# A change to a kernel

A Trainium2 kernel in raw Bass for eight cores. Each change is traced through the code before it is run; then its result is given, and at the end why.

## The inputs

The reference program's inputs, by name, type and shape, before any split over the cores:

~~~text
L0_attn_hidden_states: float32 [4, 4096, 1024]
L0_attn_Wqkv_kernel: float32 [1024, 3072]
L0_attn_Wqkv_bias: float32 [3072]
L0_attn_Wo_kernel: float32 [1024, 1024]
L0_attn_Wo_bias: float32 [1024]
L0_attn_rope_cache: float32 [256, 32, 2]
L0_ffn_W_r: float32 [1024, 1024]
L0_ffn_W_k: float32 [1024, 1024]
L0_ffn_W_v: float32 [1024, 1024]
L0_ffn_mu_r: float32 [1024]
L0_ffn_mu_k: float32 [1024]
~~~

## The kernel

This version passes the check below. Parts that the changes do not touch are left out, as marked.

~~~python
import numpy as np
import ml_dtypes
import concourse.bass as bass
import concourse.mybir as mybir
from concourse.bass_utils import run_bass_kernel_spmd
from contextlib import ExitStack
F32 = mybir.dt.float32
F16 = mybir.dt.float16
BF16 = mybir.dt.bfloat16
AF = mybir.ActivationFunctionType
ALU = mybir.AluOpType
AX = mybir.AxisListType
AP = bass.AP
NH, HD, DM = 16, 64, 1024
NT = 18
FIRST, LAST = 2, 17
GROUPS = {1: [[0, 1], [2, 3, 4, 5], [6, 7, 8, 9], [10, 11, 12, 13], [14, 15, 16, 17]],
          3: [[2, 3], [4, 5, 6, 7], [8, 9, 10, 11], [12, 13, 14, 15], [16, 17]]}
BLOCKS = {1: ["k0", "r0", "k1", "v0", "r1", "v1", "k2", "r2", "v2", "k3", "r3", "v3", "k4", "r4", "v4"],
          3: ["k0", "r0", "v0", "k1", "r1", "v1", "k2", "r2", "v2", "k3", "r3", "v3", "k4", "r4", "v4"]}
PAIRS = {st: [(g, tl[2 * i:2 * i + 2], 256 * i) for g, tl in enumerate(GROUPS[st]) for i in range(len(tl) // 2)]
         for st in GROUPS}
PAIRS_TO = {st: [sum(1 for p in PAIRS[st] if p[0] <= g) for g in range(len(GROUPS[st]))] for st in GROUPS}
XPAR = {1: 0, 3: 1}
def units_of_ffn():
    order, kind_no = {}, {}
    for st in GROUPS:
        n, kn = 0, {"k": 0, "r": 0, "v": 0}
        for b in BLOCKS[st]:
            kind, g = b[0], int(b[1:])
            subs = range(8) if kind == "k" else [(i, js) for i in range(len(GROUPS[st][g])) for js in range(2)]
            for s in subs:
                order[st, kind, g, s] = n
                kind_no[st, kind, g, s] = kn[kind]
                n += 1
                kn[kind] += 1
        for kind in "krv":
            kind_no[st, kind, "all"] = kn[kind]
    return order, kind_no
UN, UK = units_of_ffn()
ORDER_KIND = {st: [None] * sum(1 for key in UN if key[0] == st) for st in GROUPS}
for _key, _n in UN.items():
    ORDER_KIND[_key[0]][_n] = (_key[1], UK[_key])
LN_LIST = [(1, t) for t in range(NT)] + [(2, t) for t in range(8)] + [(2, "H")] + [(2, t) for t in range(8, NT)]
LN_LIST += [(3, t) for t in range(FIRST, LAST + 1)]
LN = {key: n for n, key in enumerate(LN_LIST)}
PE_TRANSPOSED = 6
def tp_of(key):
    n = LN[key]
    if n < PE_TRANSPOSED:
        return "tev", n + 1
    return f"tp{n % 2}", 16 * ((n - PE_TRANSPOSED) // 2 + 1)
def slot(ph, t):
    return t % 8 if ph == 1 else (t + 2) % 8
def slot_counts(plan):
    count, at = [0] * 8, {}
    for ph, t in plan:
        count[slot(ph, t)] += 16
        at[ph, t] = count[slot(ph, t)]
    return at
BY_POOL = [(2, t) for t in range(NT)] + [(3, t) for t in range(FIRST, FIRST + 8)]
LD = slot_counts([(1, t) for t in range(NT)] + [(3, t) for t in range(FIRST + 8, LAST + 1)])
LD.update(slot_counts(BY_POOL))
STO = slot_counts([(1, t) for t in range(NT)] + [(3, t) for t in range(FIRST, LAST + 1)])
STO.update(slot_counts([(2, t) for t in range(FIRST, LAST + 1)]))
def ld_sem(ph, t):
    return f"{'ldg' if (ph, t) in BY_POOL else 'ld'}{slot(ph, t)}"
def sto_sem(ph, t):
    return f"{'stg' if ph == 2 else 'sto'}{slot(ph, t)}"
STEPS = 22
# ... lines 71 to 96 left out
def kv_slot(t):
    return 5 if t == 1 else t % 5
def window(i):
    return [0, 1, 2] if i == 1 else [i - 1, i, i + 1 if i < LAST else 1]
SLOT_R, SLOT_K, SLOT_V, SLOT_Q2, SLOT_K2 = 0, 1, 2, 3, 4
SLOT_V2, SLOT_O2 = SLOT_K, SLOT_R
SLOTS = {1: dict(k=SLOT_K, r=SLOT_R, v=SLOT_V), 3: dict(k=SLOT_K2, r=SLOT_Q2, v=SLOT_V)}
def build_nc():
    nc = bass.Bass("TRN2", target_bir_lowering=False)
    dt = nc.dram_tensor
    x0_d = dt("x0", [NT * 128, DM], F32, kind="ExternalInput").ap()
    wqkv_d = dt("wqkv", [DM, 3 * DM], F32, kind="ExternalInput").ap()
    wqkvb_d = dt("wqkvb", [1, 3 * DM], F32, kind="ExternalInput").ap()
    bvt_d = dt("bvt", [128, 8], F32, kind="ExternalInput").ap()
    wo_d = dt("wo", [DM, DM], F32, kind="ExternalInput").ap()
    wob_d = dt("wob", [1, DM], F32, kind="ExternalInput").ap()
    wr_d = dt("wr", [DM, DM], F32, kind="ExternalInput").ap()
    wk_d = dt("wk", [DM, DM], F32, kind="ExternalInput").ap()
    wv_d = dt("wv", [DM, DM], F32, kind="ExternalInput").ap()
    mu_d = dt("mu", [128, 16], F32, kind="ExternalInput").ap()
    cs_d = dt("cs", [128, 2, 3, 64], F32, kind="ExternalInput").ap()
    ident_d = dt("identx", [128, 128], F16, kind="ExternalInput").ap()
    gates_d = dt("gates", [128, 3, 256], BF16, kind="ExternalInput").ap()
    bsel_d = dt("bsel", [128, 1], F32, kind="ExternalInput").ap()
    out_d = dt("out", [16 * 128, DM], F32, kind="ExternalOutput").ap()
    xscr = dt("xscr", [NT * 128, DM], F32).ap()
    nscr = dt("nscr", [NT + 1, 256], F32).ap()
    st = ExitStack()
    sb = lambda n, s, d: st.enter_context(nc.sbuf_tensor(n, s, d))
    xs_sb = sb("xs_sb", [128, 8, DM], F32)
    w_sb = sb("w_sb", [128, 5, 8, DM], F16)
    ln_tm = sb("ln_tm", [128, 2, DM], F16)
    ident = sb("ident", [128, 128], F16)
    row0 = sb("row0", [128, 128], F16)
    gates_sb = sb("gates_sb", [128, 3, 256], BF16)
    mu_sb = sb("mu_sb", [128, 16], F32)
    negmu = sb("negmu", [128, 16], F32)
    bsel_sb = sb("bsel_sb", [128, 1], F32)
    bns = sb("bns", [128, 2, 12], F32)
    mv = sb("mv", [128, 4, 4], F32)
    consts = sb("consts", [128, 2], F32)
    hcol = sb("hcol", [128, 8], F16)
    knq = sb("knq", [128, NT + 1, 2], F32)
    nall = sb("nall", [128, 128, 2], F32)
    kq = sb("kq", [128, NT + 1, 2], F32)
    cb = sb("cb", [128, NT], F32)
    cbt = sb("cbt", [128, 2], F32)
    nrm = sb("nrm", [128, NH], F32)
    zs = sb("zs", [128, 2, 4], F32)
    rt = sb("rt", [128, 2, 3, 64], F16)
    ffn, att = {}, {}
    FFN_TILES = [("lnf", [128, 2, 8, 272], F16), ("d_fm", [128, 8, 256], F16),
                 ("xk1", [128, 8, 512], F16), ("xr1", [128, 8, 512], F16),
                 ("kf1", [128, 8, 512], F16), ("xk0", [128, 8, 512], F16), ("xr0", [128, 8, 512], F16),
                 ("kf0", [128, 8, 512], F16), ("th", [128, 4, DM], F32), ("t_sb", [128, 2, 512], F32)]
    ATT_TILES = [("ln2fm", [128, 2, 8, 128], F16), ("k_tm", [128, DM], F16), ("q_tm", [128, DM], F16),
                 ("krot", [128, DM], F16), ("qrot", [128, 2 * DM], F16), ("t1", [128, DM], F16),
# ... lines 154 to 159 left out
    with ExitStack() as s1:
        for n, s, d in FFN_TILES:
            ffn[n] = s1.enter_context(nc.sbuf_tensor(n, s, d))
    with ExitStack() as s2:
        for n, s, d in ATT_TILES:
            att[n] = s2.enter_context(nc.sbuf_tensor(n, s, d))
    pj = st.enter_context(nc.psum_tensor("pj", [128, 2, 512], F32))
    pv = st.enter_context(nc.psum_tensor("pv", [128, 2, 512], F32))
    sc = st.enter_context(nc.psum_tensor("sc", [128, 2, 1024], F32))
    def bank(st_, n):
        b = (n + (2 if st_ == 3 else 0)) % 8
        if b < 2:
            return pj[:, b, :]
        if b < 4:
            return pv[:, b - 2, :]
        return sc[:, (b - 4) // 2, 512 * (b % 2):512 * (b % 2) + 512]
    names = ["cst", "idn", "wk0", "wk1", "wr0", "wr1", "wv", "wq", "wka", "wva", "wo", "w3k", "w3r", "gb", "gc", "tpe", "tev",
             "tp0", "tp1", "stt", "rs", "ap", "dve", "pl", "pre", "hc"]
    names += [f"{n}{i}" for n in ("ld", "sto", "ldg", "stg") for i in range(8)]
    for stg in (1, 3):
        names += [f"{n}_{stg}" for n in ("pc", "mxk", "mxr", "mk", "mr", "mv", "ek", "er", "sq", "ev", "rd")]
    names += ["mu", "ea", "eo", "kb", "qb", "rk", "rq", "sqk", "sqq", "one", "kn", "qn", "nw", "nr", "kq", "cb", "zero",
              "tk", "tq", "ta", "score", "exp", "gate", "pvd", "nm"]
    S = {n: st.enter_context(nc.semaphore(n)) for n in names}
    xtile = lambda ph, t: xs_sb[:, slot(ph, t), :]
    xkb = [ffn["xk0"], ffn["xk1"]]
    xrb = [ffn["xr0"], ffn["xr1"]]
    kfb = [ffn["kf0"], ffn["kf1"]]
    lnf, d_fm, th, t_sb = ffn["lnf"], ffn["d_fm"], ffn["th"], ffn["t_sb"]
    def gpsimd_program(g):
        own = [0]
        def step(inst):
            own[0] += 1
            return inst.then_inc(S["pl"], 1)
        def weights(sl, src, cols, sem, lo=0, n=DM):
            g.dma_start(w_sb[:, sl, :, lo:lo + n],
                        AP(src.tensor, cols + lo, [[src.shape[1], 128], [128 * src.shape[1], 8], [1, n]])
                        ).then_inc(S[sem], 16)
        def rstd(n):
            s = n % 4
            g.wait_ge(S["stt"], n + 1)
            step(g.tensor_scalar(mv[:, s, 2:3], mv[:, s, 1:2], 1e-5, None, ALU.add))
            g.wait_ge(S["pl"], own[0])
            g.tensor_tensor(mv[:, s, 3:4], mv[:, s, 2:3], consts[:, 0:1], ALU.pow).then_inc(S["rs"], 1)
        def chunk(sl, src, cols, c, sem):
            g.dma_start(w_sb[:, sl, c, :], AP(src.tensor, c * 128 * src.shape[1] + cols, [[src.shape[1], 128], [1, DM]])
                        ).then_inc(S[sem], 16)
        def load(ph, t):
            src = xscr[t * 128:(t + 1) * 128, :]
            g.dma_start(xtile(ph, t), src).then_inc(S[ld_sem(ph, t)], 16)
        g.wait_ge(S["ld0"], 16)
        g.wait_ge(S["ld1"], 16)
        weights(SLOT_K, wk_d, 0, "wk0", 0, 512)
        g.wait_ge(S["pre"], 1)
        for n in range(2):
            rstd(n)
        weights(SLOT_K, wk_d, 0, "wk1", 512, 512)
        weights(SLOT_R, wr_d, 0, "wr0", 0, 512)
        weights(SLOT_R, wr_d, 0, "wr1", 512, 512)
        for n in range(2, 4):
            rstd(n)
        weights(SLOT_V, wv_d, 0, "wv")
        for n in range(4, 6):
            rstd(n)
        done = 0
        for gr in (2, 3, 4):
            for t in GROUPS[1][gr]:
                rstd(LN[1, t])
            g.wait_ge(S["pc_1"], PAIRS_TO[1][gr])
            upto = {2: 5, 3: 10, 4: 16}[gr]
            for c in range(done, upto):
                if c < 8:
                    chunk(SLOT_K2, wqkv_d, DM, c, "wka")
                else:
                    chunk(SLOT_Q2, wqkv_d, 0, c - 8, "wq")
            done = upto
        for t in range(4):
            g.wait_ge(S[sto_sem(1, t + 10)], STO[1, t + 10])
            g.wait_ge(S[sto_sem(1, t)], STO[1, t])
            load(2, t)
        for t in range(2):
            rstd(LN[2, t])
        g.wait_ge(S["mxr_1"], len(PAIRS[1]))
        g.dma_start(att["bqk"][:, :], AP(wqkvb_d.tensor, 0, [[0, 128], [1, 2 * DM]])).then_inc(S["gb"], 16)
        g.wait_ge(S["mk_1"], UK[1, "k", "all"])
        weights(SLOT_V2, wqkv_d, 2 * DM, "wva")
        g.wait_ge(S["mr_1"], UK[1, "r", "all"])
        g.wait_ge(S["rd_1"], UK[1, "v", "all"])
        g.dma_start(att["bo_in"][:, :], wob_d).then_inc(S["gc"], 16)
        g.dma_start(att["bvt_sb"][:, :], bvt_d).then_inc(S["gc"], 16)
        for t in range(4, 8):
            g.wait_ge(S[sto_sem(1, t + 10)], STO[1, t + 10])
            g.wait_ge(S[sto_sem(1, t)], STO[1, t])
            load(2, t)
        def stabiliser(i):
            a, b, c = window(i)
            g.wait_ge(S["kq"], i + 2)
            step(g.tensor_scalar(cbt[:, 0:1], kq[:, a, 0:1], kq[:, b, 0:1], kq[:, c, 0:1], ALU.max, ALU.max))
            g.wait_ge(S["pl"], own[0])
            step(g.tensor_tensor(cbt[:, 1:2], cbt[:, 0:1], kq[:, i + 1, 1:2], ALU.mult))
            g.wait_ge(S["pl"], own[0])
            step(g.tensor_tensor(cbt[:, 0:1], cbt[:, 1:2], consts[:, 1:2], ALU.pow))
            g.wait_ge(S["pl"], own[0])
            g.tensor_scalar(cb[:, i:i + 1], cbt[:, 0:1], -0.125, None, ALU.mult).then_inc(S["cb"], 1)
        def w3_chunk(c):
            if c < 8:
                chunk(SLOT_K2, wk_d, 0, c, "w3k")
            else:
                chunk(SLOT_Q2, wr_d, 0, c - 8, "w3r")
        for t in range(STEPS):
            if t >= 1 and t + 1 < NT:
                rstd(LN[2, t + 1])
            if FIRST <= t - 5 <= LAST:
                j = t - 5
                g.wait_ge(S["eo"], EO[t - 1, "o", 1])
                g.dma_start(xscr[j * 128:(j + 1) * 128, :], xtile(2, j)).then_inc(S[sto_sem(2, j)], 16)
            if t < 4:
                for c in (2 * t, 2 * t + 1):
                    chunk(SLOT_O2, wo_d, 0, c, "wo")
            if t == 4:
                g.wait_ge(S["ap"], LN[2, 0] + 1)
                load(2, 8)
            if t == 18:
# ... lines 283 to 296 left out
            if t == 6:
                rstd(LN[2, "H"])
                g.wait_ge(S["ap"], LN[2, "H"] + 1)
                load(2, 9)
            if t == LAST:
# ... lines 302 to 311 left out
        g.wait_ge(S["eo"], EO[21, "o", 1])
        g.dma_start(xscr[LAST * 128:(LAST + 1) * 128, :], xtile(2, LAST)).then_inc(S[sto_sem(2, LAST)], 16)
        g.wait_ge(S[sto_sem(2, LAST)], STO[2, LAST])
        g.wait_ge(S[sto_sem(2, 9)], STO[2, 9])
        load(3, 9)
        for u in range(6, LAST + 1):
            rstd(LN[3, u])
        for sn in ("wk0", "wk1", "wr0", "wr1", "wv", "wva"):
            g.wait_ge(S[sn], 16)
        for sn in ("wq", "wka", "wo", "w3k", "w3r"):
            g.wait_ge(S[sn], 128)
    def sync_program(y):
        def load(ph, t):
            src = x0_d if ph == 1 else xscr
            y.dma_start(xtile(ph, t), src[t * 128:(t + 1) * 128, :]).then_inc(S[ld_sem(ph, t)], 16)
        def ffn_transpose(stg, t):
            p = next(i for i, pr in enumerate(PAIRS[stg]) if t in pr[1])
            o = 16 + 128 * PAIRS[stg][p][1].index(t)
            y.wait_ge(S["ap"], LN[stg, t] + 1)
            if p >= 2:
                y.wait_ge(S[f"mxr_{stg}"], p - 1)
                y.wait_ge(S[f"pc_{stg}"], p)
            y.dma_start(lnf[:, p % 2, :, o:o + 128], ln_tm[:, LN[stg, t] % 2, :], transpose=True
                        ).then_inc(S[tp_of((stg, t))[0]], 16)
        def ffn_store(stg, t):
            g = next(i for i, tl in enumerate(GROUPS[stg]) if t in tl)
            y.wait_ge(S[f"rd_{stg}"], UK[stg, "v", g, (GROUPS[stg][g].index(t), 1)] + 1)
            dst = xscr[t * 128:(t + 1) * 128, :] if stg == 1 else out_d[(t - FIRST) * 128:(t - FIRST + 1) * 128, :]
            y.dma_start(dst, xtile(stg, t)).then_inc(S[sto_sem(stg, t)], 16)
        def load_after_store(ph, t):
            y.wait_ge(S[sto_sem(ph, t - 8)], STO[ph, t - 8])
            if ph == 3:
                y.wait_ge(S[sto_sem(2, t)], STO[2, t])
            load(ph, t)
        def ffn_sync(stg):
            for g in range(len(GROUPS[stg])):
                for t in GROUPS[stg][g]:
                    ffn_store(stg, t)
                for t in GROUPS[stg][g]:
                    if t + 8 <= LAST:
                        load_after_store(stg, t + 8)
                if g + 2 < len(GROUPS[stg]):
                    for t in GROUPS[stg][g + 2]:
                        ffn_transpose(stg, t)
                if stg == 1 and g == 3:
                    for t in range(2):
                        y.wait_ge(S["ap"], LN[2, t] + 1)
                        if t == 0:
                            y.wait_ge(S["mxr_1"], len(PAIRS[1]))
                        y.dma_start(att["ln2fm"][:, t % 2, :, :], ln_tm[:, LN[2, t] % 2, :], transpose=True
                                    ).then_inc(S[tp_of((2, t))[0]], 16)
        ffn_sync(1)
        for t in range(STEPS):
            if 1 <= t <= NT + 1:
                y.wait_ge(S["nw"], 16 * t)
                if t >= 2:
                    y.wait_ge(S["kq"], t - 1)
                y.dma_start(nall[:, :, :], AP(nscr.tensor, 256 * (t - 1), [[0, 128], [2, 128], [1, 2]])
                            ).then_inc(S["nr"], 16)
            if t >= 1 and t + 1 < NT:
                y.wait_ge(S["ap"], LN[2, t + 1] + 1)
                y.wait_ge(S["mu"], U2[t - 1, "v", 1] + 1)
                y.dma_start(att["ln2fm"][:, (t + 1) % 2, :, :], ln_tm[:, LN[2, t + 1] % 2, :], transpose=True
                            ).then_inc(S[tp_of((2, t + 1))[0]], 16)
            if 1 <= t - 4 <= LAST:
# ... lines 377 to 400 left out
            if t == 6:
                y.wait_ge(S["ap"], LN[2, "H"] + 1)
                y.dma_start(att["hfm"][:, :, :], ln_tm[:, LN[2, "H"] % 2, :], transpose=True
                            ).then_inc(S[tp_of((2, "H"))[0]], 16)
            if t in (18, 19):
# ... lines 406 to 412 left out
            ffn_transpose(3, t)
        ffn_sync(3)
        for t in range(LAST - 7, LAST + 1):
            y.wait_ge(S[sto_sem(3, t)], STO[3, t])
    def transposed(a, t):
        p = t // 2
        a.wait_ge(S["tpe"], t + 1)
        if p == 2:
            a.wait_ge(S["mxr_1"], 1)
            a.wait_ge(S["pc_1"], 2)
        a.activation(lnf[:, p % 2, :, 16 + 128 * (t % 2):144 + 128 * (t % 2)],
                     sc[:, t % 2, :].rearrange("p (c n) -> p c n", c=8), AF.Copy).then_inc(S["tev"], 1)
    def ffn_act(a, stg):
        for b in BLOCKS[stg]:
            kind, g = b[0], int(b[1:])
            n = 128 * len(GROUPS[stg][g])
            if stg == 1 and b == "k0":
                for t in range(4):
                    transposed(a, t)
            if stg == 1 and b == "r0":
                for t in range(4, PE_TRANSPOSED):
                    transposed(a, t)
            if kind == "k":
                kf = kfb[g % 2]
                for j in range(8):
                    u = UK[stg, "k", g, j]
                    a.wait_ge(S[f"mk_{stg}"], u + 1)
                    if j == 0 and g >= 2:
                        m = len(GROUPS[stg][g - 2]) - 1
                        a.wait_ge(S[f"mv_{stg}"], UK[stg, "v", g - 2, (m, 1)] + 1)
                    a.activation(kf[:, j, 0:n], bank(stg, UN[stg, "k", g, j])[:, 0:n], AF.Relu
                                 ).then_inc(S[f"ek_{stg}"], 1)
                    if j >= 2 and j % 2 == 0:
                        a.wait_ge(S[f"ek_{stg}"], u)
                        a.activation(kf[:, j - 2:j, 0:n], kf[:, j - 2:j, 0:n], AF.Square
                                     ).then_inc(S[f"sq_{stg}"], 1)
                a.wait_ge(S[f"ek_{stg}"], UK[stg, "k", g, 7] + 1)
                a.activation(kf[:, 6:8, 0:n], kf[:, 6:8, 0:n], AF.Square).then_inc(S[f"sq_{stg}"], 1)
            elif kind == "r":
                for i in range(len(GROUPS[stg][g])):
                    for js in range(2):
                        a.wait_ge(S[f"mr_{stg}"], UK[stg, "r", g, (i, js)] + 1)
                        if g >= 1 and i == 0 and js == 0:
                            m = len(GROUPS[stg][g - 1]) - 1
                            a.wait_ge(S[f"ev_{stg}"], UK[stg, "v", g - 1, (m, 1)] + 1)
                        a.activation(th[:, i, 512 * js:512 * (js + 1)], bank(stg, UN[stg, "r", g, (i, js)]),
                                     AF.Tanh, scale=0.5).then_inc(S[f"er_{stg}"], 1)
    def scalar_program(a):
        def load(t):
            a.dma_start(xtile(1, t), x0_d[t * 128:(t + 1) * 128, :]).then_inc(S[ld_sem(1, t)], 16)
        load(0)
        load(1)
        a.dma_start(ident[:, :], ident_d).then_inc(S["idn"], 16)
        load(2)
        load(3)
        for o, i in ((mu_sb[:, :], mu_d), (bsel_sb[:, :], bsel_d), (gates_sb[:, :, :], gates_d)):
            a.dma_start(o, i).then_inc(S["cst"], 16)
        a.dma_start(t_sb[:, 0, 0:384], cs_d.rearrange("p a b d -> p (a b d)")).then_inc(S["cst"], 16)
        for t in range(4, 8):
            load(t)
        ffn_act(a, 1)
        for t in range(STEPS):
            i = t - 3
            for n in range(8):
                if 1 <= i <= LAST:
                    p = 8 * (i - 1) + n
                    a.wait_ge(S["score"], p + 1)
                    if n == 0:
                        a.wait_ge(S["cb"], i)
                    if p >= 4:
                        a.wait_ge(S["pvd"], p - 3)
                    a.activation(att["probs"][:, p % 4, :], sc[:, p % 2, 0:768], AF.Exp,
                                 bias=cb[:, i:i + 1], scale=0.125).then_inc(S["exp"], 1)
                un = units_of_step(t)
                u = un[n] if n < len(un) else None
                if u is not None and u[0] in "kqv":
                    name, js = u
                    key = (t, name, js)
                    src = pj[:, U2[key] % 2, :]
                    a.wait_ge(S["mu"], U2[key] + 1)
                    if name == "k":
                        if t >= 1:
                            a.wait_ge(S["rk"], t)
                            a.wait_ge(S["sqk"], t)
                        dst = att["k_tm"][:, 512 * js:512 * (js + 1)]
                    elif name == "q":
                        if t >= 2:
                            a.wait_ge(S["rq"], t - 1)
                            a.wait_ge(S["sqq"], t - 1)
                        dst = att["q_tm"][:, 512 * js:512 * (js + 1)]
                    else:
                        if t == 0:
                            a.wait_ge(S["zero"], 1)
                        if t >= 5:
                            a.wait_ge(S["pvd"], 8 * (t - 4))
                        dst = AP(att["vaug"], kv_slot(t) * NH * 65 + 65 * 8 * js, [[6 * NH * 65, 128], [65, 8], [1, 64]])
                    a.activation(dst, src, AF.Copy).then_inc(S["ea"], 1)
                if n == 3 and t < NT:
                    a.wait_ge(S["kb"], t + 1)
                    if t >= 2:
                        a.wait_ge(S["qn"], t - 1)
                    a.activation(att["sqn"][:, :], att["k_tm"][:, :], AF.Square).then_inc(S["sqk"], 1)
                if n == 5 and 1 <= t < NT:
                    a.wait_ge(S["qb"], t)
                    a.wait_ge(S["kn"], t + 1)
                    a.activation(att["sqn"][:, :], att["q_tm"][:, :], AF.Square).then_inc(S["sqq"], 1)
        ffn_act(a, 3)
    own = [0]
    def step(inst):
        own[0] += 1
        return inst.then_inc(S["dve"], 1)
    def stats(v, key):
        n = LN[key]
        ph, t = key
        if t == "H":
            v.wait_ge(S["eo"], EO[5, "o", 1])
            x = xtile(2, 1)
        else:
            v.wait_ge(S[ld_sem(ph, t)], LD[ph, t])
            x = xtile(ph, t)
        for h in range(2):
            step(v.bn_stats(bns[:, n % 2, 6 * h:6 * h + 6], x[:, 512 * h:512 * (h + 1)]))
        v.wait_ge(S["dve"], own[0])
        v.bn_aggr(mv[:, n % 4, 0:2], bns[:, n % 2, :]).then_inc(S["stt"], 1)
    def apply(v, key):
        n = LN[key]
        x = xtile(2, 1) if key[1] == "H" else xtile(*key)
        v.wait_ge(S["rs"], n + 1)
        if n >= 2:
            sem, val = tp_of(LN_LIST[n - 2])
            v.wait_ge(S[sem], val)
        v.tensor_scalar(ln_tm[:, n % 2, :], x, mv[:, n % 4, 0:1], mv[:, n % 4, 3:4], ALU.subtract, ALU.mult
                        ).then_inc(S["ap"], 1)
    def mix_delta(v, stg, p):
        g, tl, o = PAIRS[stg][p]
        b = p % 2
        col = AP(lnf, b * 8 * 272 + 15, [[2 * 8 * 272, 128], [272, 8], [1, 1]])
        end = AP(lnf, (1 - b) * 8 * 272 + 271, [[2 * 8 * 272, 128], [272, 8], [1, 1]])
        for t in tl:
            sem, val = tp_of((stg, t))
            v.wait_ge(S[sem], val)
        if stg == 1 and p == 0:
            v.memset(col, 0.0).then_inc(S["pc_1"], 1)
        elif stg == 3 and p == 0:
            v.wait_ge(S["hc"], 1)
            v.tensor_copy(col, AP(hcol, 0, [[8, 128], [1, 8], [1, 1]])).then_inc(S["pc_3"], 1)
        elif tl[0] == FIRST:
            v.wait_ge(S["cst"], 64)
            v.tensor_scalar(col, end, bsel_sb[:, 0:1], None, ALU.mult).then_inc(S[f"pc_{stg}"], 1)
        else:
            v.tensor_copy(col, end).then_inc(S[f"pc_{stg}"], 1)
        v.wait_ge(S[f"pc_{stg}"], p + 1)
        step(v.tensor_tensor(d_fm[:, :, :], lnf[:, b, :, 16:272], lnf[:, b, :, 15:271], ALU.subtract))
    def mix_part(v, stg, p, which, lo, hi):
        g, tl, o = PAIRS[stg][p]
        b = p % 2
        dst = (xkb if which == "k" else xrb)[(g + XPAR[stg]) % 2]
        moff = 8 if which == "k" else 0
        if lo == 0:
            v.wait_ge(S["dve"], own[0])
            if g >= 2:
                last = 7 if which == "k" else (len(GROUPS[stg][g - 2]) - 1, 1)
                v.wait_ge(S[f"m{which}_{stg}"], UK[stg, which, g - 2, last] + 1)
        for c in range(lo, hi):
            inst = v.scalar_tensor_tensor(dst[:, c, o:o + 256], d_fm[:, c, :], negmu[:, moff + c:moff + c + 1],
                                          lnf[:, b, c, 16:272], ALU.mult, ALU.add)
        if hi == 8:
            inst.then_inc(S[f"mx{which}_{stg}"], 1)
    def mix(v, stg, p):
        mix_delta(v, stg, p)
        mix_part(v, stg, p, "k", 0, 8)
        mix_part(v, stg, p, "r", 0, 8)
    def norm_pair(v, stg, a, b):
        stats(v, (stg, a))
        stats(v, (stg, b))
        apply(v, (stg, a))
        apply(v, (stg, b))
    def v_block(v, stg, g):
        n = len(GROUPS[stg][g])
        def residual(i, js):
            u = UK[stg, "v", g, (i, js)]
            x = xtile(stg, GROUPS[stg][g][i])[:, 512 * js:512 * (js + 1)]
            v.wait_ge(S[f"ev_{stg}"], u + 1)
            v.scalar_tensor_tensor(x, t_sb[:, u % 2, :], 0.25, x, ALU.mult, ALU.add).then_inc(S[f"rd_{stg}"], 1)
        before = None
        for i in range(n):
            for js in range(2):
                u = UK[stg, "v", g, (i, js)]
                v.wait_ge(S[f"er_{stg}"], UK[stg, "r", g, (i, js)] + 1)
                v.wait_ge(S[f"mv_{stg}"], u + 1)
                if u >= 2:
                    v.wait_ge(S[f"rd_{stg}"], u - 1)
                v.scalar_tensor_tensor(t_sb[:, u % 2, :], th[:, i, 512 * js:512 * (js + 1)], 1.0,
                                       bank(stg, UN[stg, "v", g, (i, js)]), ALU.add, ALU.mult
                                       ).then_inc(S[f"ev_{stg}"], 1)
                if before is not None:
                    residual(*before)
                before = (i, js)
        residual(*before)
    def ffn_groups(v, stg):
        G = GROUPS[stg]
        for g in range(len(G)):
            v_block(v, stg, g)
            if g + 2 < len(G):
                tl = G[g + 2]
                for i in range(0, len(tl), 2):
                    norm_pair(v, stg, tl[i], tl[i + 1])
                for i in range(len(tl) // 2):
                    mix(v, stg, PAIRS_TO[stg][g + 1] + i)
            if stg == 1 and g == 3:
                norm_pair(v, 2, 0, 1)
    def vector_program(v):
        v.memset(consts[:, 0:1], -0.5)
        v.memset(knq[:, :, :], 0.0)
        v.memset(row0[:, :], 0.0).then_inc(S["one"], 1)
        v.wait_ge(S["one"], 1)
        v.memset(row0[0:1, :], 1.0)
        v.memset(consts[:, 1:2], 0.5).then_inc(S["pre"], 1)
        norm_pair(v, 1, 0, 1)
        norm_pair(v, 1, 2, 3)
        v.wait_ge(S["cst"], 64)
        step(v.tensor_scalar(negmu[:, :], mu_sb[:, :], 1.0, None, ALU.subtract))
        v.tensor_copy(rt[:, 0, :, :], AP(t_sb, 0, [[1024, 128], [64, 3], [1, 64]]))
        v.tensor_scalar(rt[:, 1, :, 0:32], AP(t_sb, 192, [[1024, 128], [64, 3], [1, 32]]), -1.0, None, ALU.mult)
        step(v.tensor_copy(rt[:, 1, :, 32:64], AP(t_sb, 224, [[1024, 128], [64, 3], [1, 32]])))
        mix(v, 1, 0)
        norm_pair(v, 1, 4, 5)
        mix(v, 1, 1)
        mix(v, 1, 2)
        ffn_groups(v, 1)
        v.wait_ge(S["mr_1"], UK[1, "r", "all"])
        v.wait_ge(S["mk_1"], UK[1, "k", "all"])
        v.memset(att["qrot"][:, :], 0.0)
        v.memset(att["bo16"][:, :], 0.0)
        v.memset(AP(att["vaug"], 64, [[6 * NH * 65, 128], [65, 6 * NH], [1, 1]]), 1.0).then_inc(S["zero"], 1)
        def gate(i, n):
            p = 8 * (i - 1) + n
            gi = 1 if i == FIRST else (2 if i == LAST else 0)
            edge = AP(att["probs"], (p % 4) * 768, [[4 * 768, 128], [512, 2], [128, 2], [1, 128]])
            msk = AP(gates_sb, gi * 256, [[768, 128], [128, 2], [0, 2], [1, 128]])
            v.wait_ge(S["exp"], p + 1)
            v.tensor_tensor(edge, edge, msk, ALU.mult).then_inc(S["gate"], 1)
        def norm(i, r):
            q = 4 * (i - 1) + r
            src = lambda off, w: AP(pv, (q % 2) * 512 + off, [[1024, 128], [65, 4], [1, w]])
            v.wait_ge(S["pvd"], 8 * (i - 1) + 2 * r + 2)
            step(v.tensor_scalar(zs[:, 0, :], src(64, 1), 1e-30, None, ALU.max))
            v.wait_ge(S["dve"], own[0])
            step(v.reciprocal(zs[:, 1, :], zs[:, 0, :]))
            v.wait_ge(S["dve"], own[0])
            if r == 0 and i >= 3:
                v.wait_ge(S["ta"], 16 * (i - 2))
            v.tensor_tensor(AP(att["attn_tm"], (i % 2) * DM + 256 * r, [[2 * DM, 128], [64, 4], [1, 64]]), src(0, 64),
                            AP(zs, 4, [[8, 128], [1, 4], [0, 64]]), ALU.mult).then_inc(S["nm"], 1)
        heads = lambda tl, off: AP(tl, off, [[DM, 128], [128, 8], [64, 2], [1, 64]])
        swapped = lambda tl: AP(tl, 32, [[DM, 128], [64, 16], [-32, 2], [1, 32]])
        halves = lambda tl: AP(tl, 0, [[DM, 128], [64, 16], [32, 2], [1, 32]])
        def rope_products(t, src):
            par = 2 if t == 1 else t % 2
            step(v.tensor_tensor(heads(att["t1"], 0), heads(src, 0),
                                 AP(rt, par * 64, [[384, 128], [0, 8], [0, 2], [1, 64]]), ALU.mult))
            step(v.tensor_tensor(halves(att["t2"]), swapped(src),
                                 AP(rt, 192 + par * 64, [[384, 128], [0, 16], [32, 2], [1, 32]]), ALU.mult))
        def k_bias(t):
            v.wait_ge(S["ea"], EA[t, "k", 1])
            if t == 0:
                v.wait_ge(S["gb"], 16)
            v.tensor_tensor(att["k_tm"][:, :], att["k_tm"][:, :], att["bqk"][:, DM:2 * DM], ALU.add
                            ).then_inc(S["kb"], 1)
        def k_rope_a(t):
            v.wait_ge(S["kb"], t + 1)
            rope_products(t, att["k_tm"])
        def k_rope_b(t):
            v.wait_ge(S["dve"], own[0])
            if t >= 1:
                v.wait_ge(S["tk"], 16 * t)
            v.tensor_tensor(att["krot"][:, :], att["t1"][:, :], att["t2"][:, :], ALU.add).then_inc(S["rk"], 1)
        def q_bias(t):
            v.wait_ge(S["ea"], EA[t, "q", 1])
            v.tensor_tensor(att["q_tm"][:, :], att["q_tm"][:, :], att["bqk"][:, 0:DM], ALU.add
                            ).then_inc(S["qb"], 1)
        def q_rope_a(t):
            v.wait_ge(S["qb"], t)
            rope_products(t, att["q_tm"])
        def q_rope_b(t):
            v.wait_ge(S["dve"], own[0])
            if t >= 2:
                v.wait_ge(S["tq"], 16 * (t - 1))
            v.tensor_tensor(AP(att["qrot"], 0, [[2 * DM, 128], [256, 8], [192, 2], [1, 64]]),
                            heads(att["t1"], 0), heads(att["t2"], 0), ALU.add).then_inc(S["rq"], 1)
        def max_norm(src, dst, sem, ready, val):
            v.wait_ge(S[ready], val)
            step(v.tensor_reduce(nrm[:, :], src[:, :].rearrange("p (h d) -> p h d", h=NH), AX.X, ALU.add))
            v.wait_ge(S["dve"], own[0])
            v.tensor_reduce(dst, nrm[:, :], AX.X, ALU.max).then_inc(S[sem], 1)
        def spread_norms(t):
            v.wait_ge(S["nr"], 16 * (t + 1))
            v.tensor_reduce(kq[:, t, :], nall[:, :, :].rearrange("p k b -> p b k"), AX.X, ALU.max
                            ).then_inc(S["kq"], 1)
        def out_half(t, js):
            h = slice(512 * js, 512 * (js + 1))
            if t == 4:
                v.wait_ge(S["gc"], 32)
                v.wait_ge(S["mu"], U2[t, "b", js] + 1)
                v.tensor_tensor(att["bo16"][0:1, h], pj[0:1, U2[t, "b", js] % 2, :], att["bo_in"][:, h], ALU.add
                                ).then_inc(S["eo"], 1)
            elif 1 <= t - 4 <= LAST:
                x = xtile(2, t - 4)[:, h]
                v.wait_ge(S["mu"], U2[t, "o", js] + 1)
                v.tensor_tensor(x, pj[:, U2[t, "o", js] % 2, :], x, ALU.add).then_inc(S["eo"], 1)
        def attended(i):
            return 1 <= i <= LAST
        for t in range(STEPS):
# ... lines 726 to 795 left out
            if t == 6:
                stats(v, (2, "H"))
                apply(v, (2, "H"))
            if t == 7:
                sem, val = tp_of((2, "H"))
                v.wait_ge(S[sem], val)
                v.tensor_scalar(AP(hcol, 0, [[8, 128], [1, 8], [1, 1]]),
                                AP(att["hfm"], 127, [[8 * 128, 128], [128, 8], [1, 1]]),
                                bsel_sb[:, 0:1], None, ALU.mult).then_inc(S["hc"], 1)
        out_half(21, 1)
        mix_part(v, 3, 1, "k", 0, 8)
        norm_pair(v, 3, 6, 7)
        mix_part(v, 3, 1, "r", 0, 8)
        mix(v, 3, 2)
        ffn_groups(v, 3)
    def transpose(t, i):
        t.wait_ge(S["ap"], i + 1)
        if i == 0:
            t.wait_ge(S["idn"], 16)
        if i >= 2:
            t.wait_ge(S["tev"], i - 1)
        for c in range(8):
            last = t.matmul(sc[:, i % 2, 128 * c:128 * (c + 1)], ln_tm[:, i % 2, 128 * c:128 * (c + 1)], ident[:, :],
                            start=True, stop=True)
        last.then_inc(S["tpe"], 1)
    def ffn_pe(t, stg):
        W = SLOTS[stg]
        for b in BLOCKS[stg]:
            kind, g = b[0], int(b[1:])
            tl = GROUPS[stg][g]
            n = 128 * len(tl)
            xp = (g + XPAR[stg]) % 2
            subs = range(8) if kind == "k" else [(i, js) for i in range(len(tl)) for js in range(2)]
            if stg == 1 and b == "k0":
                for i in range(4):
                    transpose(t, i)
            if stg == 1 and b == "r0":
                t.wait_ge(S["ek_1"], 8)
                for i in range(4, PE_TRANSPOSED):
                    transpose(t, i)
            for s in subs:
                u = UN[stg, kind, g, s]
                first = s in (0, (0, 0))
                if kind == "k" and first:
                    t.wait_ge(S[f"mxk_{stg}"], PAIRS_TO[stg][g])
                if kind == "r" and first:
                    t.wait_ge(S[f"mxr_{stg}"], PAIRS_TO[stg][g])
                if kind == "v" and first:
                    t.wait_ge(S[f"sq_{stg}"], 4 * (g + 1))
                if g == 0 and stg == 1 and kind == "k" and s in (0, 4):
                    t.wait_ge(S["wk0" if s == 0 else "wk1"], 16)
                if g == 0 and stg == 1 and kind == "r" and s in ((0, 0), (0, 1)):
                    t.wait_ge(S["wr0" if s == (0, 0) else "wr1"], 16)
                if g == 0 and stg == 1 and kind == "v" and first:
                    t.wait_ge(S["wv"], 16)
                if g == 0 and stg == 3 and kind in "kr" and first:
                    t.wait_ge(S["w3k" if kind == "k" else "w3r"], 128)
                if stg == 1 and 4 <= u < 8:
                    t.wait_ge(S["tev"], 4)
                if stg == 1 and 12 <= u < 16:
                    t.wait_ge(S["tev"], PE_TRANSPOSED)
                if u >= 8:
                    kind8, no8 = ORDER_KIND[stg][u - 8]
                    t.wait_ge(S[f"e{kind8}_{stg}"], no8 + 1)
                elif stg == 3:
                    t.wait_ge(S["exp"], 8 * LAST)
                    t.wait_ge(S["nm"], 4 * LAST)
                    if u >= 6:
                        t.wait_ge(S["eo"], EO[21, "o", u - 6])
                ps = bank(stg, u)
                for c in range(8):
                    if kind == "k":
                        last = t.matmul(ps[:, 0:n], w_sb[:, W["k"], c, 128 * s:128 * (s + 1)], xkb[xp][:, c, 0:n],
                                        start=(c == 0), stop=(c == 7))
                    else:
                        i, js = s
                        src = xrb[xp] if kind == "r" else kfb[g % 2]
                        last = t.matmul(ps, src[:, c, 128 * i:128 * (i + 1)],
                                        w_sb[:, W[kind], c, 512 * js:512 * (js + 1)],
                                        start=(c == 0), stop=(c == 7))
                last.then_inc(S[f"m{kind}_{stg}"], 1)
    def tensor_program(t):
        ffn_pe(t, 1)
        def scores(i, n):
            p = 8 * (i - 1) + n
            if n == 0:
                t.wait_ge(S["tk"], 16 * min(i + 2, NT))
                t.wait_ge(S["tq"], 16 * i)
            if p >= 2:
                t.wait_ge(S["exp"], p - 1)
            for ci, w in enumerate(window(i)):
                last = t.matmul(sc[:, p % 2, 256 * ci:256 * (ci + 1)], att["kT"][:, kv_slot(w), n, :],
                                att["qT"][:, i % 4, 2 * n:2 * n + 2, :], start=True, stop=True)
            last.then_inc(S["score"], 1)
# ... lines 890 to 905 left out
        def unit(s, name, js):
# ... lines 907 to 922 left out
            if u < 2:
                t.wait_ge(S["ev_1"], UK[1, "v", "all"])
            elif U2_LIST[u - 2][1] in "bo":
                t.wait_ge(S["eo"], EO[U2_LIST[u - 2]])
# ... lines 927 to 957 left out
        def _(t):
            tensor_program(t)
        @block.vector
        def _(v):
            vector_program(v)
        @block.scalar
        def _(a):
            scalar_program(a)
        @block.gpsimd
        def _(g):
            gpsimd_program(g)
        @block.sync
        def _(y):
            sync_program(y)
# ... lines 972 to 982 left out
    wv = np.ascontiguousarray(inputs["L0_ffn_W_v"], dtype=np.float32).T.copy()
# ... lines 984 to 1001 left out
    for core in range(8):
# ... lines 1003 to 1021 left out
_NC_CACHE = None
def kernel(**inputs):
    global _NC_CACHE
    in_maps = host_prep(inputs)
    if _NC_CACHE is None:
        _NC_CACHE = build_nc()
    res = run_bass_kernel_spmd(_NC_CACHE, in_maps, core_ids=list(range(8)))
    out = np.empty((4, 4096, DM), np.float32)
    for core in range(8):
        b, h = core // 2, core % 2
        out[b, h * 2048:(h + 1) * 2048] = res.results[core]["out"]
    return out
~~~

## The check

Each version is built for the chip and then run in the instruction-level simulator with its race detector on. The run must end, and the outputs must be finite and agree with the reference within bounds. A version can fail by a data race, a semaphore race, a deadlock, NaN or inf, wrong values, a read of memory that it has not written, or a refusal by the build. The simulator fills memory that was never written with NaN and refuses most reads of bytes that still belong to an earlier tile. The race detector takes semaphore waits and drains, with what follows from them, as order. Queue order serves between TensorE's matmuls and transposes, except in the row-tile case below; on another engine it does not order a compute instruction's write after an earlier compute instruction's read, whatever the distance. It also counts as data races, when nothing orders them, two engines on one PSUM bank and 32-partition quadrant, reads included; two matmuls from different row tiles of one tiling mode into one bank and quadrant; and two Pool instructions in which different Q7 cores both read or both write the same 16 partitions, the cores being counted from each operand's start partition. A wait on an engine's compute instruction covers its earlier compute instructions. Most reads of SBUF or PSUM bytes last written under another tensor's name are refused, padding included.

## Change 1, to the kernel above

~~~diff
--- before.py
+++ after.py
@@ -16,19 +16,27 @@
 FIRST, LAST = 2, 17
 GROUPS = {1: [[0, 1], [2, 3, 4, 5], [6, 7, 8, 9], [10, 11, 12, 13], [14, 15, 16, 17]],
           3: [[2, 3], [4, 5, 6, 7], [8, 9, 10, 11], [12, 13, 14, 15], [16, 17]]}
-BLOCKS = {1: ["k0", "r0", "k1", "v0", "r1", "v1", "k2", "r2", "v2", "k3", "r3", "v3", "k4", "r4", "v4"],
+BLOCKS = {1: ["k0", "k1", "r0", "r1a", "v0", "r1b", "v1", "k2", "r2", "v2", "k3", "r3", "v3", "k4", "r4", "v4"],
           3: ["k0", "r0", "v0", "k1", "r1", "v1", "k2", "r2", "v2", "k3", "r3", "v3", "k4", "r4", "v4"]}
 PAIRS = {st: [(g, tl[2 * i:2 * i + 2], 256 * i) for g, tl in enumerate(GROUPS[st]) for i in range(len(tl) // 2)]
          for st in GROUPS}
 PAIRS_TO = {st: [sum(1 for p in PAIRS[st] if p[0] <= g) for g in range(len(GROUPS[st]))] for st in GROUPS}
 XPAR = {1: 0, 3: 1}
+def block_of(stg, b):
+    kind, g = b[0], int(b[1])
+    n = len(GROUPS[stg][g])
+    if kind == "k":
+        return kind, g, list(range(8))
+    lo, hi = {"": (0, n), "a": (0, n // 2), "b": (n // 2, n)}[b[2:]]
+    return kind, g, [(i, js) for i in range(lo, hi) for js in range(2)]
+def th_slot(stg, g, i):
+    return (i + 2) % 4 if stg == 1 and g == 1 else i
 def units_of_ffn():
     order, kind_no = {}, {}
     for st in GROUPS:
         n, kn = 0, {"k": 0, "r": 0, "v": 0}
         for b in BLOCKS[st]:
-            kind, g = b[0], int(b[1:])
-            subs = range(8) if kind == "k" else [(i, js) for i in range(len(GROUPS[st][g])) for js in range(2)]
+            kind, g, subs = block_of(st, b)
             for s in subs:
                 order[st, kind, g, s] = n
                 kind_no[st, kind, g, s] = kn[kind]
@@ -132,6 +140,7 @@
     mu_sb = sb("mu_sb", [128, 16], F32)
     negmu = sb("negmu", [128, 16], F32)
     bsel_sb = sb("bsel_sb", [128, 1], F32)
+    nmr = sb("nmr", [128, PE_TRANSPOSED], F32)
     bns = sb("bns", [128, 2, 12], F32)
     mv = sb("mv", [128, 4, 4], F32)
     consts = sb("consts", [128, 2], F32)
@@ -200,7 +209,13 @@
             g.wait_ge(S["stt"], n + 1)
             step(g.tensor_scalar(mv[:, s, 2:3], mv[:, s, 1:2], 1e-5, None, ALU.add))
             g.wait_ge(S["pl"], own[0])
-            g.tensor_tensor(mv[:, s, 3:4], mv[:, s, 2:3], consts[:, 0:1], ALU.pow).then_inc(S["rs"], 1)
+            if n < PE_TRANSPOSED:
+                step(g.tensor_tensor(mv[:, s, 3:4], mv[:, s, 2:3], consts[:, 0:1], ALU.pow))
+                g.wait_ge(S["pl"], own[0])
+                g.tensor_scalar(nmr[:, n:n + 1], mv[:, s, 0:1], mv[:, s, 3:4], -1.0, ALU.mult, ALU.mult
+                                ).then_inc(S["rs"], 1)
+            else:
+                g.tensor_tensor(mv[:, s, 3:4], mv[:, s, 2:3], consts[:, 0:1], ALU.pow).then_inc(S["rs"], 1)
         def chunk(sl, src, cols, c, sem):
             g.dma_start(w_sb[:, sl, c, :], AP(src.tensor, c * 128 * src.shape[1] + cols, [[src.shape[1], 128], [1, DM]])
                         ).then_inc(S[sem], 16)
@@ -214,13 +229,13 @@
         for n in range(2):
             rstd(n)
         weights(SLOT_K, wk_d, 0, "wk1", 512, 512)
-        weights(SLOT_R, wr_d, 0, "wr0", 0, 512)
-        weights(SLOT_R, wr_d, 0, "wr1", 512, 512)
         for n in range(2, 4):
             rstd(n)
-        weights(SLOT_V, wv_d, 0, "wv")
+        weights(SLOT_R, wr_d, 0, "wr0", 0, 512)
         for n in range(4, 6):
             rstd(n)
+        weights(SLOT_R, wr_d, 0, "wr1", 512, 512)
+        weights(SLOT_V, wv_d, 0, "wv")
         done = 0
         for gr in (2, 3, 4):
             for t in GROUPS[1][gr]:
@@ -329,7 +344,7 @@
             o = 16 + 128 * PAIRS[stg][p][1].index(t)
             y.wait_ge(S["ap"], LN[stg, t] + 1)
             if p >= 2:
-                y.wait_ge(S[f"mxr_{stg}"], p - 1)
+                y.wait_ge(S[f"mxr_{stg}"], 3 if stg == 1 and p == 3 else p - 1)
                 y.wait_ge(S[f"pc_{stg}"], p)
             y.dma_start(lnf[:, p % 2, :, o:o + 128], ln_tm[:, LN[stg, t] % 2, :], transpose=True
                         ).then_inc(S[tp_of((stg, t))[0]], 16)
@@ -360,6 +375,9 @@
                             y.wait_ge(S["mxr_1"], len(PAIRS[1]))
                         y.dma_start(att["ln2fm"][:, t % 2, :, :], ln_tm[:, LN[2, t] % 2, :], transpose=True
                                     ).then_inc(S[tp_of((2, t))[0]], 16)
+        y.wait_ge(S["wk1"], 16)
+        load(1, 6)
+        load(1, 7)
         ffn_sync(1)
         for t in range(STEPS):
             if 1 <= t <= NT + 1:
@@ -422,14 +440,25 @@
             a.wait_ge(S["pc_1"], 2)
         a.activation(lnf[:, p % 2, :, 16 + 128 * (t % 2):144 + 128 * (t % 2)],
                      sc[:, t % 2, :].rearrange("p (c n) -> p c n", c=8), AF.Copy).then_inc(S["tev"], 1)
+    def apply_early(a, t):
+        a.wait_ge(S["rs"], t + 1)
+        if t >= 2:
+            a.wait_ge(S["tev"], t - 1)
+        a.activation(ln_tm[:, t % 2, :], xtile(1, t), AF.Identity, bias=nmr[:, t:t + 1], scale=mv[:, t % 4, 3:4]
+                     ).then_inc(S["ap"], 1)
     def ffn_act(a, stg):
         for b in BLOCKS[stg]:
-            kind, g = b[0], int(b[1:])
+            kind, g, subs = block_of(stg, b)
             n = 128 * len(GROUPS[stg][g])
             if stg == 1 and b == "k0":
-                for t in range(4):
+                for t in range(0, 4, 2):
+                    apply_early(a, t)
+                    apply_early(a, t + 1)
                     transposed(a, t)
-            if stg == 1 and b == "r0":
+                    transposed(a, t + 1)
+            if stg == 1 and b == "k1":
+                for t in range(4, PE_TRANSPOSED):
+                    apply_early(a, t)
                 for t in range(4, PE_TRANSPOSED):
                     transposed(a, t)
             if kind == "k":
@@ -449,14 +478,14 @@
                 a.wait_ge(S[f"ek_{stg}"], UK[stg, "k", g, 7] + 1)
                 a.activation(kf[:, 6:8, 0:n], kf[:, 6:8, 0:n], AF.Square).then_inc(S[f"sq_{stg}"], 1)
             elif kind == "r":
-                for i in range(len(GROUPS[stg][g])):
-                    for js in range(2):
-                        a.wait_ge(S[f"mr_{stg}"], UK[stg, "r", g, (i, js)] + 1)
-                        if g >= 1 and i == 0 and js == 0:
-                            m = len(GROUPS[stg][g - 1]) - 1
-                            a.wait_ge(S[f"ev_{stg}"], UK[stg, "v", g - 1, (m, 1)] + 1)
-                        a.activation(th[:, i, 512 * js:512 * (js + 1)], bank(stg, UN[stg, "r", g, (i, js)]),
-                                     AF.Tanh, scale=0.5).then_inc(S[f"er_{stg}"], 1)
+                for i, js in subs:
+                    a.wait_ge(S[f"mr_{stg}"], UK[stg, "r", g, (i, js)] + 1)
+                    if g >= 1 and js == 0 and th_slot(stg, g, i) == 0:
+                        m = len(GROUPS[stg][g - 1]) - 1
+                        a.wait_ge(S[f"ev_{stg}"], UK[stg, "v", g - 1, (m, 1)] + 1)
+                    a.activation(th[:, th_slot(stg, g, i), 512 * js:512 * (js + 1)],
+                                 bank(stg, UN[stg, "r", g, (i, js)]), AF.Tanh, scale=0.5
+                                 ).then_inc(S[f"er_{stg}"], 1)
     def scalar_program(a):
         def load(t):
             a.dma_start(xtile(1, t), x0_d[t * 128:(t + 1) * 128, :]).then_inc(S[ld_sem(1, t)], 16)
@@ -468,7 +497,7 @@
         for o, i in ((mu_sb[:, :], mu_d), (bsel_sb[:, :], bsel_d), (gates_sb[:, :, :], gates_d)):
             a.dma_start(o, i).then_inc(S["cst"], 16)
         a.dma_start(t_sb[:, 0, 0:384], cs_d.rearrange("p a b d -> p (a b d)")).then_inc(S["cst"], 16)
-        for t in range(4, 8):
+        for t in range(4, 6):
             load(t)
         ffn_act(a, 1)
         for t in range(STEPS):
@@ -602,7 +631,7 @@
                 v.wait_ge(S[f"mv_{stg}"], u + 1)
                 if u >= 2:
                     v.wait_ge(S[f"rd_{stg}"], u - 1)
-                v.scalar_tensor_tensor(t_sb[:, u % 2, :], th[:, i, 512 * js:512 * (js + 1)], 1.0,
+                v.scalar_tensor_tensor(t_sb[:, u % 2, :], th[:, th_slot(stg, g, i), 512 * js:512 * (js + 1)], 1.0,
                                        bank(stg, UN[stg, "v", g, (i, js)]), ALU.add, ALU.mult
                                        ).then_inc(S[f"ev_{stg}"], 1)
                 if before is not None:
@@ -628,17 +657,24 @@
         v.wait_ge(S["one"], 1)
         v.memset(row0[0:1, :], 1.0)
         v.memset(consts[:, 1:2], 0.5).then_inc(S["pre"], 1)
-        norm_pair(v, 1, 0, 1)
-        norm_pair(v, 1, 2, 3)
+        for t in range(4):
+            stats(v, (1, t))
         v.wait_ge(S["cst"], 64)
         step(v.tensor_scalar(negmu[:, :], mu_sb[:, :], 1.0, None, ALU.subtract))
         v.tensor_copy(rt[:, 0, :, :], AP(t_sb, 0, [[1024, 128], [64, 3], [1, 64]]))
         v.tensor_scalar(rt[:, 1, :, 0:32], AP(t_sb, 192, [[1024, 128], [64, 3], [1, 32]]), -1.0, None, ALU.mult)
         step(v.tensor_copy(rt[:, 1, :, 32:64], AP(t_sb, 224, [[1024, 128], [64, 3], [1, 32]])))
+        stats(v, (1, 4))
+        stats(v, (1, 5))
         mix(v, 1, 0)
-        norm_pair(v, 1, 4, 5)
-        mix(v, 1, 1)
-        mix(v, 1, 2)
+        mix_delta(v, 1, 1)
+        mix_part(v, 1, 1, "k", 0, 8)
+        mix_delta(v, 1, 2)
+        mix_part(v, 1, 2, "k", 0, 8)
+        mix_part(v, 1, 2, "r", 0, 8)
+        v.wait_ge(S["mxr_1"], 2)
+        step(v.tensor_tensor(d_fm[:, :, :], lnf[:, 1, :, 16:272], lnf[:, 1, :, 15:271], ALU.subtract))
+        mix_part(v, 1, 1, "r", 0, 8)
         ffn_groups(v, 1)
         v.wait_ge(S["mr_1"], UK[1, "r", "all"])
         v.wait_ge(S["mk_1"], UK[1, "k", "all"])
@@ -821,15 +857,14 @@
     def ffn_pe(t, stg):
         W = SLOTS[stg]
         for b in BLOCKS[stg]:
-            kind, g = b[0], int(b[1:])
+            kind, g, subs = block_of(stg, b)
             tl = GROUPS[stg][g]
             n = 128 * len(tl)
             xp = (g + XPAR[stg]) % 2
-            subs = range(8) if kind == "k" else [(i, js) for i in range(len(tl)) for js in range(2)]
             if stg == 1 and b == "k0":
                 for i in range(4):
                     transpose(t, i)
-            if stg == 1 and b == "r0":
+            if stg == 1 and b == "k1":
                 t.wait_ge(S["ek_1"], 8)
                 for i in range(4, PE_TRANSPOSED):
                     transpose(t, i)
~~~

### Trace

1. Hunks in order.
   - `BLOCKS[1]` becomes k0, k1, r0, r1a, v0, r1b, v1 and so on. `block_of` yields the sub-units and `th_slot` rotates the `th` slots for stage 1 group 1.
   - `nmr` [128, 6] F32 is new in SBUF.
   - `rstd(n)` for n < 6 adds a Pool product into `nmr` and moves the `rs` increment onto it.
   - The wr0, wr1 and wv loads move later on Pool.
   - The sync transpose of pair 3 waits for `mxr_1` 3. Tiles 6 and 7 are loaded from the sync queue after `wk1`.
   - `apply_early` on ScalarE takes over the normalisation of tiles 0 to 5 (`ln_tm`, `ap`). The transposes of tiles 4 and 5 move from r0 to k1.
   - The tanh loop uses `subs` and `th_slot`, and so does `v_block`.
   - VectorE start: `norm_pair` for tiles 0 to 5 becomes bare `stats`, and the mix order becomes pair 0, pair 1 k, pair 2 k and r, pair 1 r.
   - `ffn_pe` uses `block_of` and gates the last transposes on k1.

2. Units of stage 1: k0 is 0-7, k1 8-15, r0 16-19, r1a 20-23, v0 24-27, r1b 28-31, v1 32-39. Units 12-15 use banks 4-7, which are `sc`, where tiles 4 and 5 are transposed. Is the bank free? `t.wait_ge(S["ek_1"], 8)` comes before transposes 4 and 5, and `12 <= u < 16` waits for `tev` 6. Both still fit, since k1 now holds those units. Every `u >= 8` waits for the eviction of unit u-8. Units 28-31 wait for er 5 to 8 (r1a), and ScalarE runs r1a before r1b, so nothing cycles there.

3. `th` slots: r0 writes 0 and 1. r1a writes (0+2)%4 = 2 and 3. r1b writes 0 and 1, and at slot 0 with js 0 waits for `ev_1` of the last v0 unit, 4. DVE reads v1 through the same `th_slot`. r2 at slot 0 waits for the last v1 `ev`, which covers all four slots. v0 precedes r1b on TensorE, so that wait can be met. No fault here.

4. `nmr` operands: Pool reads `mv` in SBUF and writes SBUF, and `mv[:, s, 3:4]` is waited for through `pl`. ScalarE's scale and bias are [128,1] SBUF operands, which the Trainium skill's ScalarE page allows as per-partition pointers. The value is x·rstd − mean·rstd, the same normalisation. The growth is 24 bytes per partition.

5. `apply_early` writing `ln_tm`: for t = 2 it waits for `tev` 1. `transposed(0)` waited for `tpe` 1, so TensorE has read slot 0. t = 3 waits for `tev` 2, t = 4 for 3 and t = 5 for 4, each issued earlier on ScalarE. The order apply 0, apply 1, transposed 0, transposed 1 leaves no cycle with `transpose(2)`, which waits for `ap` 3 and `tev` 1. `ap` changes engine at 7: DVE's `apply` for n = 6 waits for `tev` 5, whose instruction follows apply 5 on ScalarE. So increments 1-6 precede it.

6. `d_fm`: pair 2's delta write follows a wait for `pc_1` 3, on a DVE copy issued after pair 1's k part, so its reads are covered. The recomputed pair 1 delta waits for `mxr_1` 2, incremented by pair 2's last r instruction. It reads `lnf[:, 1]`, whose column 15 pair 1's `pc_1` multiply wrote. Buffer 1 is not overwritten before the sync wait for `mxr_1` 3. The order of `mxr_1` is pairs 0, 2, 1, so p = 4 waiting for 3 covers pair 2 as well. TensorE's r0 waits for 1 and r1a for 3, both right. `transposed(4)` waits for `mxr_1` 1 and `pc_1` 2, which cover pair 0 and its end column.

7. The removed `norm_pair` calls took `apply` away from DVE, and with it `v.wait_ge(S["rs"], n + 1)`. Which accesses did that wait order? `mv` has four slots by n % 4, so tile 4 reuses the slot of tile 0. In `stats(v, (1, 4))` the write is `v.bn_aggr(mv[:, n % 4, 0:2], ...)`, into mv[:, 0, 0:2]. The earlier readers of those two columns are in Pool's `rstd(0)`: `mv[:, s, 1:2]` by the add of 1e-5, and now `mv[:, s, 0:1]` by the `nmr` product, which ends with `rs` 1.

8. What does DVE wait for between `stats(0)` and `stats(4)`'s `bn_aggr`? Walking the new list: `ld0` to `ld3` at 16, its own `dve` counts, `cst` 64, then `ld4` at 16. The loads of tiles 4 and 5 are issued by ScalarE's queue before `ffn_act`, with no wait in front. `cst` comes from DMAs on the same queue. None of these descends from Pool. The first DVE wait that does is in `mix(v, 1, 0)`: `tev` 1 and 2, through `ap` and `rs`. It stands after `stats(v, (1, 4))` and `stats(v, (1, 5))`.

9. Could the Pool side be ordered the other way? `rstd(0)` waits for `pre` and `stt` ≥ 1, which puts it after `bn_aggr` of tile 0 and not before or after that of tile 4. Before `rstd(0)` Pool issues the wk0 DMA and waits for `ld0` and `ld1`. None of this is waited for by DVE. So Pool's reads of mv[:, 0, 0:2] and DVE's second write there are unordered on any schedule. In the old text `norm_pair(v, 1, 0, 1)` had `apply` wait for `rs` 1 and 2 before any `stats(4)`, so that order is lost. Tile 5 against tile 1 in slot 1 is the same.

10. A second place: `rstd(4)` writes mv[:, 0, 2:3] and then mv[:, 0, 3:4] after only `stt` 5 and its own `pl`. ScalarE's `apply_early(0)` reads mv[:, 0, 3:4] as its scale. Between `rstd(0)` and `rstd(4)` Pool waits for `stt` values alone, with weight DMAs in between; nothing waits for `ap` 1 or `tev` 1. `stt` 5 comes from DVE, which, by step 8, has not waited for ScalarE either. This write after read is also unordered. If it struck, the scale of tile 0 would be wrong, but the detector needs only the missing order.

11. `bns` slot reuse: `stats(2)` rewrites slot 0 after `bn_aggr(0)`. `stats(1)`'s wait for `dve` is on instructions issued after `bn_aggr(0)`, so that is covered. The sync loads of tiles 6 and 7 wait for `wk1`, which Pool issues after `rstd(1)`. DVE first needs them in group 2, and nothing that `wk1` depends on waits for them. No deadlock appears.

12. Weighing: the block order, `th`, `d_fm` and bank paths close. The `mv` slots do not. DVE's `bn_aggr` of tile 4 against Pool's `rstd(0)` reads lacks any ordering wait, and so does Pool's rewrite of the rstd column against ScalarE's read. These come at the very start of the run, before any value could reach an output. Some lines are left out (parts of `gpsimd_program`, `sync_program` and others), but the places named are printed whole. The forecast is a data race on `mv`.

Verdict before the run: it fails with a data race (chance of passing: 4 in 100).

### Result

The version failed with a data race.

~~~text
RaceCondition: Single-core race (core 0)
WRITE(mv) without proper synchronization with prior op READ(mv) which is Pool instruction #6, but this WRITE is only synchronized with Pool instructions through #4.
Prior Instruction I-8872 :  PL TensorScalarPtr out=[dt.float32@mv_set+2:[[16, 128], [1, 1]]] in=[dt.float32@mv_set+1:[[16, 128], [1, 1]], 0.00001] op0=AluOpType.add reverse0=False op1=AluOpType.bypass reverse1=False apply_transpose=False is_tensor_scalar_addr=False is_scalar_tensor_tensor=False is_tensor_tensor_scan=False negate_second_output=False  update:S[pl]++1
Current Instruction I-5098 : DVE BNStatsAggregate out=[dt.float32@mv_set:[[16, 128], [1, 2]]] in=[dt.float32@bns_set:[[24, 128], [1, 12]]]  update:S[stt]++1
~~~

## Trying a fix

Steps 7 to 9 found it: DVE's BNStatsAggregate is tile 4's `bn_aggr`, and Pool #6 is `rstd(0)`'s 1e-5 add reading `mv_set+1`. The order covers Pool only through #4. `ap` 2 supplies it, and closes step 10's ScalarE race too; a wait on `rs` alone would not.

~~~diff
--- before.py
+++ after.py
@@ -665,4 +665,5 @@
         v.tensor_scalar(rt[:, 1, :, 0:32], AP(t_sb, 192, [[1024, 128], [64, 3], [1, 32]]), -1.0, None, ALU.mult)
         step(v.tensor_copy(rt[:, 1, :, 32:64], AP(t_sb, 224, [[1024, 128], [64, 3], [1, 32]])))
+        v.wait_ge(S["ap"], 2)
         stats(v, (1, 4))
         stats(v, (1, 5))
~~~

`ap` 2 follows `rs` 2 and both ScalarE scale reads, so `bn_aggr` of tiles 4 and 5 comes after every reader of their slots; `stt` 5 and 6 carry that order to Pool's rewrites. No cycle: `apply_early(0)` and `apply_early(1)` need only stats 0 and 1. The slot reuses by tiles 6 to 9 are ordered through `tev`. The remaining risk is a hidden second fault in the reordered mixes or in left-out lines, though the printed paths close. Chance of passing: 88 in 100.

The patched version passed the check.

The pass confirms that with `ap` 2 before `stats(v, (1, 4))` the race is gone and nothing deadlocks; the patched version was not run on a chip. The patch cures the fault. It gives up the overlap of the `bn_stats` of tiles 4 and 5 with `apply_early(0)` and `apply_early(1)`. The printed code shows no other place to mend.

## Why change 1 failed

The rule is the check's: semaphore waits, drains and what follows from them order a write after another engine's read. Before the change, `apply` on VectorE held `v.wait_ge(S["rs"], n + 1)`, which ordered Pool's reads of `mv` before the slots were reused. `mix(v, 1, 0)` also stood before `norm_pair(v, 1, 4, 5)`, and its waits for `tev` 1 and 2 would still order those reads through `ap` and `rs`; the change put `stats(v, (1, 4))` and `stats(v, (1, 5))` in front of it. The Trainium skill's architecture page calls unsynchronised concurrent access to one memory a real hazard, so a chip could give tile 0 tile 4's variance or mean (not run).

The trace in hindsight. The forecast was right. Step 8 decided it, by listing the VectorE waits before `stats(v, (1, 4))` and finding none from Pool; step 7 names the read in the message and step 9 finds it unordered.

Two phrases are false, without effect. Step 9 says of Pool's waits for `ld0` and `ld1` "None of this is waited for by DVE", yet VectorE waits for both, as step 8 lists; the loads order neither engine after the other. Step 10 says "Pool waits for `stt` values alone", but each `rstd` also has `g.wait_ge(S["pl"], own[0])`, which is Pool's own semaphore.

Step 10's second fault, `rstd(4)` rewriting the scale that `apply_early(0)` reads, is not named by the message. The patched version lacks it: `stt` 5 now follows `ap` 2.

To carry over. When a change moves a consumer to another engine, or moves a write ahead of other waits, list the waits that no longer precede the write and check whether one of them guarded reuse of a rotating slot, as `rs` did for `mv` with four slots and six early tiles.
